# A change to a kernel

A Trainium2 kernel in raw Bass. Each change is traced through the code before it is run; then its result is given, and at the end why.

## The inputs

The reference program's inputs, by name, type and shape:

~~~text
L0_attn_x: float32 [8, 1024, 512]
L0_attn_Wq: float32 [512, 512]
L0_attn_Wk: float32 [512, 512]
L0_attn_Wv: float32 [512, 512]
L0_attn_Wo: float32 [512, 512]
L0_attn_bo: float32 [512]
L0_attn_wk_comp: float32 [16]
L0_attn_wv_comp: float32 [16]
L0_attn_pe: float32 [16, 512]
L0_attn_Wg: float32 [512, 3]
L0_attn_bg: float32 [3]
L0_ffn_base_W: float32 [512, 512]
L0_ffn_base_b: float32 [512]
L0_ffn_shared_A: float32 [16, 512]
L0_ffn_shared_B: float32 [512, 16]
L0_ffn_routed_A: float32 [6, 16, 512]
L0_ffn_routed_B: float32 [6, 512, 16]
L0_ffn_router_W: float32 [6, 512]
L0_ffn_router_b: float32 [6]
L0_c: float32 [8, 512]
L0_wmod: float32 [512, 3072]
~~~

## The kernel

This version passes the check below. Parts that the changes do not touch are left out, as marked.

~~~python
from contextlib import ExitStack
import numpy as np
import concourse.bass as bass
from concourse import mybir
F32 = mybir.dt.float32
F32R = mybir.dt.float32r
BF16 = mybir.dt.bfloat16
U32 = mybir.dt.uint32
ALU = mybir.AluOpType
ACT = mybir.ActivationFunctionType
AX = mybir.AxisListType
P = 128
B, S, D = 8, 1024, 512
NT = S // P
NC = D // P
H, HD = 16, 32
CB, NB = 16, 64
SB, TOPK = 8, 2
NSEL = SB * TOPK
CS = NSEL + NB
E, R = 6, 16
NZ = R + E * R
# ... lines 23 to 26 left out
C_ID, C_ROT, C_BLK, C_TOK, C_IO, C_WM, C_CM, C_END = np.cumsum(
    [0, P, NT * 2 * HD, 2 * (NB - 8) + 8, NT * NSEL, 8, 3 * P, NT * NB]).tolist()
def constants():
# ... lines 30 to 37 left out
    half = HD // 2
# ... lines 39 to 43 left out
    out[:, C_BLK:C_TOK] = np.arange(2 * (NB - 8) + 8)[None] - (NB - 8) == p[:, None] // CB
    out[:, C_TOK:C_IO] = (tok - np.arange(NSEL) % SB).reshape(P, -1)
    out[:, C_IO:C_WM] = np.arange(8)
    return out
N_FIRST = 2
# ... lines 49 to 58 stand in the diff
R_STEPS = 13
QUADS = 3 * NT
FIRST_ORDER = [("Q", 0), ("K", 1), ("QT", 0), ("G", 1), ("Y", 0), ("KT", 0),
               ("H2T", 0), ("Z", 1), ("F", 0), ("ZT", 1), ("V", 1), ("HT", 0)]
SLOT_ORDER = [("Y", 1), ("Q", 0), ("K", 1), ("QT", 0), ("G", 0), ("H2T", 0),
# ... lines 64 to 79 left out
SEGMENTS = {"pro": SETUP_UNITS + HEAD_UNITS + TURN_UNITS,
            "loop": units_of([FIRST_ORDER] + [SLOT_ORDER] * (NT - 2) + [TURN_ORDER]),
            "epi": units_of([END_FIRST_ORDER] + [END_SLOT_ORDER] * (NT - 2) + [LAST_ORDER])}
def m_unit(seg, b, name, t):
    i, bank = next((i, u[2]) for i, u in enumerate(SEGMENTS[seg]) if u[:2] == (name, t))
    before = sum(u[2] == bank for u in SEGMENTS[seg][:i])
    per = {s: sum(u[2] == bank for u in units) for s, units in SEGMENTS.items()}
# ... lines 87 to 92 left out
def group(g):
    return divmod(g, 2)
def head_column(half, j, i):
# ... lines 96 to 101 stand in the diff
    with ExitStack() as ctx:
        def sb(name, shape, dt=F32):
            return ctx.enter_context(nc.sbuf_tensor(name, shape, dt))
# ... lines 105 to 107 left out
        def sem(name):
            return ctx.enter_context(nc.semaphore(name))
        w_hi = sb("w_hi", [P, 3, NC, D], F32R)
        w_lo = sb("w_lo", [P, 3, NC, D], F32R)
        wo_s, wo_lo = sb_shared("wo_s", "wo_lo", [P, NC, D])
        wo_hi = sb("wo_hi", [P, NC, D], F32R)
        wbt_s, wbt_lo = sb_shared("wbt_s", "wbt_lo", [P, NC, D])
        wbt_hi = sb("wbt_hi", [P, NC, D], F32R)
        wa_s = sb("wa_s", [P, NC, NZ + E])
        wb_s = sb("wb_s", [NZ + 1, D])
        wg_s = sb("wg_s", [P, NC, 3])
        cst = sb("cst", [P, C_WM])
        ident = cst[:, C_ID:C_ROT]
# ... lines 121 to 128 left out
        csmask = sb("csmask", [P, NT, CS])
        wcol = sb("wcol", [P, 1])
        blkw = sb("blkw", [P, C_TOK - C_BLK])
        wrow = sb("wrow", [P, CB])
        peT = sb("peT", [P, NC, CB])
# ... lines 134 to 140 stand in the diff
        cT_s = sb("cT_s", [P, NC, B])
        silu = sb("silu", [P, 3, NC, B])
# ... lines 143 to 145 left out
        gbc = sb("gbc", [P, 3, D])
# ... lines 147 to 159 left out
        v_s = sb("v_s", [P, NT, D])
# ... lines 161 to 163 left out
        csv = sb("csv", [P, D])
        csk = sb("csk", [P, NC, CS])
        qs = sb("qs", [P, NC])
        imp = sb("imp", [1, NB])
        top = sb("top", [1, 8])
        topi = sb("topi", [1, 8], U32)
# ... lines 170 to 180 stand in the diff
        wmax = sb("wmax", [P, H])
        wden = sb("wden", [P, 3, H])
        pT = sb("pT", [P, 3, 2, 4, P])
        pT_prev, pT_own, pT_cs = pT[:, 0], pT[:, 1], pT[:, 2]
        aT, aT_lo = sb_shared("aT", "aT_lo", [P, NC, P])
        aT_hi = sb("aT_hi", [P, NC, P], F32R)
        xc = sb("xc", [P, 2, D])
        x1 = sb("x1", [P, D])
# ... lines 189 to 210 left out
        ps_s = ctx.enter_context(nc.psum_tensor("ps_s", [P, 4, 512], F32))
# ... lines 212 to 214 left out
        ps_t = ctx.enter_context(nc.psum_tensor("ps_t", [P, 4, P], F32))
        ps_o = ctx.enter_context(nc.psum_tensor("ps_o", [P, NC, P], F32))
        spare_t = ps_s[:, 0, :].rearrange("p (k n) -> p k n", k=4)
        ps_cv, ps_c = ps_s[:, 1, :], ps_s[:, 2, :]
        d_first, d_rest = sem("d_first"), sem("d_rest")
        d_w = sem("d_w")
        d_wo, d_wf = sem("d_wo"), sem("d_wf")
        d_mod = [sem("d_mod0"), sem("d_mod1")]
# ... lines 223 to 229 stand in the diff
        set_v, set_a, set_g = sem("set_v"), sem("set_a"), sem("set_g")
        m_full = [sem(f"m_full{i}") for i in range(5)]
# ... lines 232 to 235 left out
        tw_full, tc_full = sem("tw_full"), sem("tc_full")
        tw_done, tc_done = sem("tw_done"), sem("tc_done")
        pvw_done, pvc_done = sem("pvw_done"), sem("pvc_done")
        wr_ok = sem("wr_ok")
        cv_full, cv_done = sem("cv_full"), sem("cv_done")
# ... lines 241 to 243 left out
        cs_ok = sem("cs_ok")
        cs_exp = sem("cs_exp")
# ... lines 246 to 252 left out
        c_full, c_done = sem("c_full"), sem("c_done")
# ... lines 254 to 261 stand in the diff
        h2hi_ok, h2lo_ok = sem("h2hi_ok"), sem("h2lo_ok")
        r_ok, r_exp = sem("r_ok"), sem("r_exp")
        modc_ok, moda_ok = sem("modc_ok"), sem("moda_ok")
        whi_ok, wlo_ok = sem("whi_ok"), sem("wlo_ok")
        hhi_ok, hlo_ok = sem("hhi_ok"), sem("hlo_ok")
# ... lines 267 to 274 stand in the diff
            return ps_m[bank], m_done[bank]
# ... lines 276 to 278 left out
        def m_full_at(seg, b, name, t):
            bank, before = m_unit(seg, b, name, t)
            return m_full[bank], before + 2
        def m_done_at(seg, b, name, t):
            bank, before = m_unit(seg, b, name, t)
            return m_done[bank], before + 2
        def parts(t):
            return (0, NSEL), (NSEL, NSEL + blocks_seen(t))
        block = ctx.enter_context(nc.Block())
        @block.sync
        def _(sp):
# ... lines 290 to 303 left out
            def load_xa(T_former, b, t):
                if T_former is not None:
                    sp.wait_ge(rope_ok, 2 * T_former + 2)
                sp.dma_start(xa[:, t % 2, :], x[b, t * P:(t + 1) * P, :]).then_inc(d_xa[t % 2], 16)
            def load_xc(T, b, t):
                if T > 1:
# ... lines 310 to 319 stand in the diff
                sp.dma_start(wbt_s[:], wbt.rearrange("(c p) n -> p c n", p=P)).then_inc(d_wf, 16)
                sp.dma_start(wb_s[0:NZ, :], wb[0:NZ, :]).then_inc(d_wf, 16)
                sp.dma_start(wb_s[NZ:NZ + 1, :], wb[NZ:NZ + 1, :]).then_inc(d_wf, 16)
            load_xa(None, 0, 0)
            for i in range(3):
                sp.dma_start(w_stage[i], wqkv[:, i * D:(i + 1) * D].rearrange("(c p) n -> p c n", p=P)).then_inc(d_wqkv[i], 16)
# ... lines 326 to 342 left out
            def batch(b, a):
# ... lines 344 to 348 left out
                if a:
# ... lines 350 to 359 stand in the diff
            for b in range(B - 1):
                batch(b, True)
            batch(B - 1, False)
            sp.wait_ge(d_out, 16 * (B * NT + 1))
            sp.wait_ge(d_scr, 48)
        @block.tensor
        def _(pe_):
# ... lines 367 to 371 left out
            def mod_rows(i, chunks=range(NC)):
# ... lines 373 to 377 left out
                for c in chunks:
                    mm = pe_.matmul(ps[0:B, :], silu[:, 2, c, :], wm_ring[n % 2][:, c, :], start=(c == 0), stop=(c == NC - 1))
                if chunks[-1] == NC - 1:
                    mm.then_inc(full, 1)
            def mod_columns(name, i):
# ... lines 383 to 386 left out
                for k in range(2):
                    for c in range(NC):
                        n = (k * NC + c) * B
                        mm = pe_.transpose(ps[:, n:n + B], modr[:, k, c * P:(c + 1) * P], ident[0:B, 0:B])
# ... lines 391 to 408 left out
            def project(seg, b, t, name, col, chunks=range(NC)):
# ... lines 410 to 419 left out
                for c in chunks:
                    pe_.matmul(ps[:], h_hi[:, c, :], w_hi[:, col, c, :], start=(c == 0), stop=False)
                    pe_.matmul(ps[:], h_hi[:, c, :], w_lo[:, col, c, :], start=False, stop=False)
                    mm = pe_.matmul(ps[:], h_lo[:, c, :], w_hi[:, col, c, :], start=False, stop=(c == NC - 1))
                if c == NC - 1:
                    mm.then_inc(full, 1)
            def transpose_rot(seg, b, t, T, name, src, n):
# ... lines 427 to 429 left out
                for c in range(NC):
                    mm = pe_.transpose(ps[:, c * P:(c + 1) * P], src[:, c * P:(c + 1) * P], ident)
                mm.then_inc(full, 1)
            def gate_logits(seg, b, t, chunks=range(NC)):
# ... lines 434 to 438 left out
                for c in chunks:
                    mm = pe_.matmul(ps[:, 0:3], hT[:, c, :], wg_s[:, c, :], start=(c == 0), stop=(c == NC - 1))
# ... lines 441 to 462 stand in the diff
                pe_.wait_ge(b_ok, B_STEPS * ba + 3)
                for c in range(NC):
                    mm = pe_.matmul(ps_c[0:1, 0:NB], qs[:, c:c + 1], csk[:, c, NSEL:CS], start=(c == 0), stop=(c == NC - 1))
                mm.then_inc(c_full, 1)
            def spread_positions(ba):
                pe_.wait_ge(c_done, C_UNITS * ba + 2)
# ... lines 469 to 479 stand in the diff
                    pe_.wait_ge(tc_done, 4 * (NT * b + t) + 1)
            def cs_scores(b, t):
# ... lines 482 to 488 stand in the diff
                    for j in range(4):
                        rows = slice(HD * j, HD * j + HD)
                        mm = pe_.matmul(ps_s[:, j, c * CS:c * CS + n], qT[rows, c, t * P:(t + 1) * P], csk[rows, c, 0:n],
                                        start=True, stop=True, skip_group_check=True)
                mm.then_inc(s_full, 1)
            def window_scores(b, t, half):
                quad_free(b, t, half)
                k0, n = ((t - 1) * P, 2 * P) if t else (0, P)
                for i in range(2):
                    for j in range(4):
                        rows = slice(HD * j, HD * j + HD)
                        c = 2 * half + i
                        mm = pe_.matmul(ps_s[:, j, (i + 1) * 2 * P - n:(i + 1) * 2 * P], qT[rows, c, t * P:(t + 1) * P],
                                        kT[rows, c, k0:k0 + n], start=True, stop=True, skip_group_check=True)
                mm.then_inc(s_full, 1)
            def transpose_window(b, t, g):
                n = 4 * (NT * b + t) + g
                half, i = group(g)
# ... lines 507 to 510 left out
                for j in range(4):
                    mm = pe_.transpose(ps_t[:, j, :], pw[:, head_column(half, j, i), :], ident)
                mm.then_inc(tw_full, 1)
            def transpose_cs(b, t, g):
# ... lines 515 to 521 left out
                if former:
# ... lines 523 to 531 stand in the diff
                    cols = slice(P * c + HD * j, P * c + HD * j + HD)
                    mm = pe_.matmul(ps_o[HD * j:HD * j + HD, c, :], src[0:rows, cols], probs[0:rows, j, :], start=start, stop=stop,
                                    skip_group_check=True)
                return mm
            def window_values(b, t, g):
# ... lines 537 to 542 left out
                if t:
                    pe_.wait_ge(tw_done, 2 * n + 2)
                    add_values(g, v_s[:, t - 1, :], pT_prev[:, g % 2], True, False)
                pe_.wait_ge(tw_done, 2 * n + 3)
                add_values(g, v_s[:, t, :], pT_own[:, g % 2], False, False).then_inc(pvw_done, 1)
# ... lines 548 to 561 stand in the diff
            def output_low(seg, b, t, chunks=range(NC)):
                ps, full = m_target(seg, b, "Y", t)
                if chunks[0] == 0:
                    pe_.wait_ge(alo_ok, NT * b + t + 2)
                for c in chunks:
                    mm = pe_.matmul(ps[:], aT_lo[:, c, :], wo_hi[:, c, :], start=False, stop=(c == NC - 1))
                if c == NC - 1:
                    mm.then_inc(full, 1)
            def transpose_h2(seg, b, t):
# ... lines 571 to 573 left out
                for c in range(NC):
                    mm = pe_.transpose(ps[:, c * P:(c + 1) * P], xc[:, t % 2, c * P:(c + 1) * P], ident)
                mm.then_inc(full, 1)
            def lora_down(seg, b, t):
# ... lines 578 to 580 left out
                for c in range(NC):
                    mm = pe_.matmul(ps[:, 0:NZ + E], h2T[:, c, :], wa_s[:, c, :], start=(c == 0), stop=(c == NC - 1))
                mm.then_inc(full, 1)
            def transpose_z(seg, b, t):
                pe_.wait_ge(*m_free_at(seg, b, "ZT", t))
                ps, full = m_target(seg, b, "ZT", t)
                pe_.wait_ge(r_ok, R_STEPS * (NT * b + t + 1) + 1)
                pe_.transpose(ps[0:NZ + 1, 0:P], zr[:, :], ident).then_inc(full, 1)
            def feed(seg, b, t, chunks=range(NC)):
                ps, _ = m_target(seg, b, "F", t)
                if chunks[0] == 0:
# ... lines 592 to 599 stand in the diff
                ps, _ = m_target(seg, b, "F", t)
                if chunks[0] == 0:
                    pe_.wait_ge(h2lo_ok, NT * b + t + 2)
                for c in chunks:
                    pe_.matmul(ps[:], h2_lo[:, c, :], wbt_hi[:, c, :], start=False, stop=False)
# ... lines 605 to 612 stand in the diff
                Ta = NT * ba + t
# ... lines 614 to 705 left out
            def turn(seg, b):
# ... lines 707 to 730 left out
                transpose_window(ba, 0, 1)
# ... lines 732 to 738 stand in the diff
                    transpose_h2(seg, b, t)
# ... lines 740 to 746 left out
                spread_positions(ba)
# ... lines 748 to 754 stand in the diff
                    feed(seg, b, t, [1])
# ... lines 756 to 875 left out
        def _(act):
# ... lines 877 to 910 left out
            def h_scaled(seg, b, t, name, dst, mod, mod_sem, mod_count):
                act.wait_ge(*m_full_at(seg, b, name, t))
                ps, done = m_bank(seg, b, name, t)
# ... lines 914 to 925 left out
            def copy_v(seg, b, t):
                act.wait_ge(*m_full_at(seg, b, "V", t))
                ps, done = m_bank(seg, b, "V", t)
                act.activation(v_s[:, t, :], ps[:], ACT.Copy).then_inc(done, 1)
            def copy_qT(seg, b, t):
                act.wait_ge(*m_full_at(seg, b, "QT", t))
                ps, done = m_bank(seg, b, "QT", t)
                act.activation(qT[:, :, t * P:(t + 1) * P], ps[:].rearrange("p (c n) -> p c n", c=NC), ACT.Copy,
                               scale=float(SCALE)).then_inc(done, 1)
            def copy_kT(seg, b, t):
                act.wait_ge(*m_full_at(seg, b, "KT", t))
                ps, done = m_bank(seg, b, "KT", t)
                act.activation(kT[:, :, t * P:(t + 1) * P], ps[:].rearrange("p (c n) -> p c n", c=NC), ACT.Copy
                               ).then_inc(done, 1)
            def gate_exp(Ta):
                act.wait_ge(g_ok, G_STEPS * Ta + 2)
                act.activation(gl[:, 3:6], gl[:, 0:3], ACT.Exp, bias=gl[:, 6:7], accum_out=gl[:, 7:8]).then_inc(g_exp, 1)
# ... lines 943 to 952 stand in the diff
                    act.wait_ge(tw_full, 4 * T + 1)
                for j in range(4):
                    if j % 2 == 0:
                        act.wait_ge(wmax_ok, 4 * T + 2 * half + j // 2 + 2)
# ... lines 957 to 968 left out
            def copy_z(seg, b, t):
                act.wait_ge(*m_full_at(seg, b, "Z", t))
                ps, done = m_bank(seg, b, "Z", t)
                act.wait_ge(r_ok, R_STEPS * (NT * b + t) + 1)
                act.activation(zs[:, :], ps[:, 0:NZ + E], ACT.Copy).then_inc(done, 1)
            def router_exp(b, t):
                T = NT * b + t
                act.wait_ge(r_ok, R_STEPS * T + 3)
                act.activation(ro[:, 8:14], ro[:, 0:6], ACT.Exp, bias=ro[:, 6:7], accum_out=ro[:, 7:8]).then_inc(r_exp, 1)
            def copy_zT(seg, b, t):
                act.wait_ge(*m_full_at(seg, b, "ZT", t))
                ps, done = m_bank(seg, b, "ZT", t)
                act.activation(zT[:, :], ps[0:NZ + 1, 0:P], ACT.Copy).then_inc(done, 1)
            def probs_copy(b, t, g):
                n = 4 * (NT * b + t) + g
# ... lines 984 to 990 stand in the diff
                act.activation(aT_hi[:], ps_o[:], ACT.Copy).then_inc(ahi_ok, 1)
                act.activation(aT[:], ps_o[:], ACT.Copy).then_inc(o_done, 1)
# ... lines 993 to 1014 stand in the diff
                Ta = NT * ba + t
# ... lines 1016 to 1021 left out
                probs_copy(b, 0, 3)
# ... lines 1023 to 1029 stand in the diff
                probs_copy(b, 1, 0)
                probs_copy(b, 1, 1)
                copy_kT(seg, b, t)
                probs_copy(b, 1, 2)
                h_scaled(seg, b, t, "H2T", h2T, mod_c, modc_ok, b + 1)
# ... lines 1035 to 1069 left out
            def turn(seg, b):
# ... lines 1071 to 1079 left out
                if c2:
                    h_scaled(seg, b, t, "H2T", h2T, mod_c, modc_ok, b + 1)
                    split_h2(seg, b, t)
                copy_v(seg, b, t)
                if c2:
# ... lines 1085 to 1097 stand in the diff
                seg, b, Ta = "pro", 0, t
                mod_part(t)
                h_scaled(seg, b, t + 1, "HT", hT, mod_a, moda_ok, 1)
                gate_exp(t)
                split_h(seg, b, t + 1, t + 1, t)
# ... lines 1103 to 1108 stand in the diff
                probs_copy(b, 0, 0)
                window_exp(b, 1, 0)
                probs_copy(b, 0, 1)
                probs_copy(b, 0, 2)
                window_norm(b, 1, 0)
# ... lines 1114 to 1120 stand in the diff
                probs_copy(b, 1, 1)
                h_scaled(seg, b, t, "H2T", h2T, mod_c, modc_ok, b + 1)
# ... lines 1123 to 1168 left out
            for b in range(B - 1):
# ... lines 1170 to 1172 left out
                turn("loop", b)
            end_first("epi", B - 1)
            for s in range(2, NT):
                end_slot("epi", B - 1, s)
            last("epi", B - 1)
# ... lines 1178 to 1185 stand in the diff
            gp.wait_ge(set_g, SETUP_G + 1)
            def deviation_a(Ta):
# ... lines 1188 to 1195 left out
            def cs_subtract(b, t):
                T = NT * b + t
                gp.wait_ge(cs_ok, CS_STEPS * T + 4)
                for w, (lo, hi) in enumerate(parts(t)):
                    v = css[:, :, lo:hi]
                    gp.tensor_tensor(v, v, cm[:, w, :].unsqueeze(2).broadcast_to([P, H, hi - lo]), ALU.subtract
                                     ).then_inc(cs_shift, 1)
# ... lines 1203 to 1230 stand in the diff
            def lower_h2(b, t):
                gp.wait_ge(h2hi_ok, NT * b + t + 2)
                gp.tensor_tensor(h2_lo[:], h2T[:], h2_hi[:], ALU.subtract).then_inc(h2lo_ok, 1)
            def split_h(Ta):
                gp.wait_ge(hhi_ok, Ta + 2)
                gp.tensor_tensor(h_lo[:], hT[:], h_hi[:], ALU.subtract).then_inc(hlo_ok, 1)
# ... lines 1237 to 1243 stand in the diff
                gp.tensor_tensor(ra[:].rearrange("p (c m k) -> p c m k", c=NC, k=CB),
                                 kT[:, :, t * P:(t + 1) * P].rearrange("p c (m k) -> p c m k", k=CB),
                                 wrow[:].unsqueeze(1).unsqueeze(1).broadcast_to([P, NC, P // CB, CB]), ALU.mult
                                 ).then_inc(ckp_ok, 1)
            def first_slot(seg, b):
                t, ba = 0, b + 1
                Ta = NT * ba + t
# ... lines 1251 to 1261 stand in the diff
                lower_h2(b, t)
# ... lines 1263 to 1278 left out
            def turn(seg, b):
# ... lines 1280 to 1289 left out
                if c2:
# ... lines 1291 to 1299 stand in the diff
                rotate(seg, b, t, t, "K", kr)
                split_h(t + 1)
# ... lines 1302 to 1315 stand in the diff
            def end_slot(seg, b, s):
# ... lines 1317 to 1347 left out
        def _(dve):
            steps = [0]
            def setup(ins):
                steps[0] += 1
                ins.then_inc(set_v, 1)
                dve.wait_ge(set_v, steps[0] + 1)
# ... lines 1354 to 1362 left out
            def tables():
                setup(dve.tensor_copy(ident_b[:], ident))
                setup(dve.tensor_copy(later[:], masks[:, 0:P]))
                setup(dve.tensor_copy(keep_own[:], masks[:, P:2 * P]))
                setup(dve.tensor_copy(keep_prev[:], masks[:, 2 * P:3 * P]))
                setup(dve.memset(low[:], NEG))
                setup(dve.tensor_copy(csmask[:, :, NSEL:CS], masks[:, 3 * P:].rearrange("p (t n) -> p t n", t=NT)))
# ... lines 1370 to 1375 stand in the diff
                dve.wait_ge(*m_full_at("pro", 0, f"MOD{i}", 0))
                ps, done = m_bank("pro", 0, f"MOD{i}", 0)
                dve.tensor_copy(gpart[0], ps[0:B, :]).then_inc(done, 1)
                dve.wait_ge(*m_done_at("pro", 0, f"MOD{i}", 0))
                setup(dve.tensor_scalar(gpart[1], gpart[0], 0.0, 2.0, ALU.is_ge, ALU.mult))
# ... lines 1381 to 1411 left out
                dve.wait_ge(d_xa[tile_a % 2], 16 * (4 * (b + 1 if seg == "loop" else b) + tile_a // 2 + 1))
# ... lines 1413 to 1419 left out
            def rope(seg, b, t, name):
# ... lines 1421 to 1432 left out
                for e in range(2):
                    half = HD // 2
                    w = rot[:, t, HD + e * half:HD + (e + 1) * half].unsqueeze(1).broadcast_to([P, H, half])
                    ins = dve.tensor_tensor(r4[:, :, :, e], q4[:, :, :, 1 - e], w, ALU.mult)
# ... lines 1437 to 1474 left out
            def split_probs(b, t, g):
# ... lines 1476 to 1483 left out
                dve.copy_predicated(pT_own[:, g % 2], keep_own[:].unsqueeze(1).broadcast_to([P, 4, P]), ps_t[:]
                                    ).then_inc(tw_done, 1 if t else 2)
            def cs_mask(b, t):
# ... lines 1487 to 1493 stand in the diff
                                            ps_s[:, 2 * p:2 * p + 2, 0:4 * CS].rearrange("p j (c n) -> p j c n", c=4)[:, :, :, 0:n],
                                            mask, ALU.add)
                ins.then_inc(s_done, 1)
            def cs_max(b, t):
# ... lines 1498 to 1500 left out
                for w, (lo, hi) in enumerate(parts(t)):
                    dve.tensor_reduce(cm[:, w, :], css[:, :, lo:hi], AX.X, ALU.max).then_inc(cs_ok, 1)
                dve.wait_ge(cs_ok, base + 3)
                dve.tensor_scalar(cm[:], cm[:], FLOOR, None, ALU.max).then_inc(cs_ok, 1)
# ... lines 1505 to 1513 stand in the diff
                dve.reciprocal(cden[:, 2:4, :], cden[:, 0:2, :]).then_inc(cs_ok, 1)
                dve.wait_ge(cs_ok, base + 8)
                for w, g in ((2, 1), (3, 0)):
                    dve.tensor_scalar(cden[:, w, :], cden[:, w, :], gates[:, t, g:g + 1], None, ALU.mult).then_inc(cs_ok, 1)
            def residual(seg, b, t):
# ... lines 1519 to 1529 stand in the diff
                base = R_STEPS * T
# ... lines 1531 to 1533 left out
                if part == 0:
                    dve.wait_ge(*m_done_at(seg, b, "Z", t))
                    dve.tensor_tensor(logit, zs[:, NZ:NZ + E], rb_s[:], ALU.add).then_inc(r_ok, 1)
# ... lines 1537 to 1559 left out
                dve.scalar_tensor_tensor(out=chosen, in0=chosen, scalar=norm, in1=e, op0=ALU.mult, op1=ALU.mult
                                         ).then_inc(r_ok, 1)
                dve.wait_ge(r_ok, base + 13)
                dve.tensor_tensor(zr[:, R:NZ].rearrange("p (e r) -> p e r", e=E),
                                  zs[:, R:NZ].rearrange("p (e r) -> p e r", e=E),
                                  chosen.unsqueeze(2).broadcast_to([P, E, R]), ALU.mult).then_inc(r_ok, 1)
            def final(seg, b, t):
# ... lines 1567 to 1574 stand in the diff
            def sum_keys(Ta, t):
                dve.wait_ge(ckp_ok, Ta + 2)
                nb = P // CB
                dve.tensor_reduce(ckn[:, :, nb * t:nb * t + nb], ra[:].rearrange("p (c m k) -> p c m k", c=NC, k=CB),
                                  AX.X, ALU.add).then_inc(ckr_ok, 1)
# ... lines 1580 to 1789 left out
def kernel(L0_attn_x, L0_attn_Wq, L0_attn_Wk, L0_attn_Wv, L0_attn_Wo, L0_attn_bo, L0_attn_wk_comp, L0_attn_wv_comp,
# ... lines 1791 to 1816 left out
    ins = {k: nc.dram_tensor(f"{k}_in", a.shape, mybir.dt.from_np(a.dtype), kind="ExternalInput").ap()
           for k, a in arrays.items()}
    gscr = nc.dram_tensor("gate_rows", [3, B, D], F32, kind="Internal").ap()
# ... lines 1820 to 1823 left out
~~~

## The check

Each version is built for the chip and then run in the instruction-level simulator with its race detector on. The run must end, and the outputs must be finite and agree with the reference within bounds. A version can fail by a data race, a semaphore race, a deadlock, NaN or inf, wrong values, a read of memory that it has not written, or a refusal by the build. The simulator fills memory that was never written with NaN and refuses most reads of bytes that still belong to an earlier tile.

## Change 1, to the kernel above

~~~diff
--- before.py
+++ after.py
@@ -49,10 +49,10 @@
 N_REST = 1 + P // CB + 7
 MODS = (0, 1, 2, 5, 3, 4)
 SILU_STEPS = 3
-C_UNITS = 3
-GUARD_STEPS = 3 + 6 + 5 + 8 + 1
+C_UNITS = 2
+GUARD_STEPS = 3 + 6 + 6 + 8 + 1
 SETUP_V = GUARD_STEPS + 2
-SETUP_G = 6
+SETUP_G = 4
 CS_STEPS = 9
 G_STEPS = 3
 B_STEPS = 5 + 5 * TOPK
@@ -96,6 +96,8 @@
     return (half * 4 + j) * 2 + i
 def blocks_seen(t):
     return (t + 1) * (P // CB)
+def value_strip(t):
+    return divmod(NSEL + t * (P // CB), 32)
 def t_spare(t, g):
     return t > 0
 def program(nc, x, wqkv, wo, wbt, wa, wb, cT, wmod, bo, bg, rb, wcomp, pe, pet, wg, const, gscr, out):
@@ -134,7 +136,7 @@
         pewT = sb("pewT", [P, NC])
         ckn = sb("ckn", [P, NC, NB])
         pe_s = sb("pe_s", [P, D])
-        pew = sb("pew", [P, NB])
+        pew = sb("pew", [P, NSEL + 32])
         bg_s = sb("bg_s", [P, 3])
         rb_s = sb("rb_s", [P, E])
         ones = sb("ones", [1, P])
@@ -170,11 +172,10 @@
         pos = sb("pos", [1, 2])
         posb = sb("posb", [P, 2])
         held = sb("held", [P, 1])
-        onehot = sb("onehot", [P, TOPK, NSEL])
+        onehot = sb("onehot", [P, TOPK, 32])
         v_tiles = [ra, rbf]
         tokj = sb("tokj", [P, TOPK, SB])
         css = sb("css", [P, H, CS])
-        csp = sb("csp", [P, H, P])
         cm = sb("cm", [P, 2, H])
         cden = sb("cden", [P, 4, H])
         pw = sb("pw", [P, H, P])
@@ -223,7 +224,7 @@
         d_xa = [sem("d_xa0"), sem("d_xa1")]
         d_xc = [sem("d_xc0"), sem("d_xc1")]
         d_scr = sem("d_scr")
-        d_gbc = sem("d_gbc")
+        d_gbc = [sem(f"d_gbc{i}") for i in range(3)]
         d_out = sem("d_out")
         d_wqkv = [sem(f"d_wqkv{j}") for j in range(3)]
         started = sem("started")
@@ -254,8 +255,7 @@
         ckp_ok = sem("ckp_ok")
         ckr_ok = sem("ckr_ok")
         b_ok = sem("b_ok")
-        xb_ok = sem("xb_ok")
-        wo_ok, wf_ok, wb_ok = sem("wo_ok"), sem("wf_ok"), sem("wb_ok")
+        xb_ok, x1_ok, f_ok = sem("xb_ok"), sem("x1_ok"), sem("f_ok")
         wohi_ok, wolo_ok = sem("wohi_ok"), sem("wolo_ok")
         wfhi_ok, wflo_ok = sem("wfhi_ok"), sem("wflo_ok")
         ahi_ok, alo_ok = sem("ahi_ok"), sem("alo_ok")
@@ -267,8 +267,8 @@
         credited = (set_v, set_a, set_g, *m_full, *m_done, s_full, s_done, merged, tw_full, tc_full, tw_done,
                     tc_done, pvw_done, pvc_done, wr_ok, cv_full, cv_done, o_done,
                     wmax_ok, wn_ok, cs_ok, cs_exp, cs_shift, cs_norm, lna, lnc, lnap, lncp, rope_ok, qsum_ok, g_ok, g_exp,
-                    c_full, c_done, ckp_ok, ckr_ok, b_ok, xb_ok, wo_ok, wf_ok, r_ok, r_exp, modc_ok, moda_ok,
-                    whi_ok, wlo_ok, hhi_ok, hlo_ok, wb_ok, wohi_ok, wolo_ok, wfhi_ok, wflo_ok, ahi_ok, alo_ok,
+                    c_full, c_done, ckp_ok, ckr_ok, b_ok, xb_ok, x1_ok, f_ok, r_ok, r_exp, modc_ok, moda_ok,
+                    whi_ok, wlo_ok, hhi_ok, hlo_ok, wohi_ok, wolo_ok, wfhi_ok, wflo_ok, ahi_ok, alo_ok,
                     h2hi_ok, h2lo_ok)
         def m_bank(seg, b, name, t):
             bank, _ = m_unit(seg, b, name, t)
@@ -310,10 +310,14 @@
                     sp.wait_ge(d_out, 16 * T)
                 sp.dma_start(xc[:, t % 2, :], x[b, t * P:(t + 1) * P, :]).then_inc(d_xc[t % 2], 16)
             def load_gates(b):
-                sp.wait_ge(xb_ok, NT * b + 1)
-                sp.wait_ge(d_scr, 16 * 3)
-                for i in range(3):
-                    sp.dma_start(gbc[:, i, :], gscr[i, b, :].partition_broadcast(P)).then_inc(d_gbc, 16)
+                if b:
+                    sp.wait_ge(xb_ok, NT * b + 1)
+                else:
+                    sp.wait_ge(d_scr, 16 * 3)
+                for i in (2, 0, 1):
+                    if b and i < 2:
+                        sp.wait_ge(*m_done_at("loop", b - 1, ("Y", "F")[i], NT - 1))
+                    sp.dma_start(gbc[:, i, :], gscr[i, b, :].partition_broadcast(P)).then_inc(d_gbc[i], 16)
             def load_out():
                 sp.dma_start(wo_s[:], wo.rearrange("(c p) n -> p c n", p=P)).then_inc(d_wo, 16)
             def load_feed():
@@ -350,10 +354,6 @@
                     load_xa(NT * (b + 1) + NT - 2, (b + 2) % B, 0)
                     load_xc(NT * (b + 1), b + 1, 0)
                     load_gates(b + 1)
-                    sp.wait_ge(*m_full_at("loop", b, "Y", NT - 1))
-                    load_out()
-                    sp.wait_ge(*m_full_at("loop", b, "F", NT - 1))
-                    load_feed()
                     load_xc(NT * (b + 1) + 1, b + 1, 1)
             load_xc(0, 0, 0)
             load_xc(1, 0, 1)
@@ -441,22 +441,20 @@
                 if c == NC - 1:
                     mm.then_inc(full, 1)
             def compress(seg, b, ba, tiles):
-                half, per = NT // 2, NB // 2
-                strip = [ps_cv[NB + per * k:NB + per * (k + 1), :] for k in range(2)]
                 if tiles[0] == 0:
                     pe_.wait_ge(cv_done, ba + 1)
                     pe_.wait_ge(s_done, QUADS * ba + quad(0, 1) + 2)
-                    for k in range(2):
-                        pe_.matmul(strip[k], pew[:, 0:per], pe_s[:, :], start=True, stop=False, skip_group_check=True)
+                    for k in range(3):
+                        at = NSEL if k else 0
+                        pe_.matmul(ps_cv[32 * k:32 * k + 32, :], pew[:, at:at + 32], pe_s[:, :], start=True, stop=False,
+                                   skip_group_check=True)
                 for t in tiles:
-                    if t == half - 1:
+                    if t == NT - 1:
                         pe_.wait_ge(*m_done_at(seg, b, "V", NT - 1))
-                    off = NB - 8 - 8 * t
-                    for k in range(2):
-                        mm = pe_.matmul(strip[k], blkw[:, off:off + per], v_s[:, half * k + t, :], start=False,
-                                        stop=(t == half - 1), skip_group_check=True)
-                if t == half - 1:
-                    mm.then_inc(cv_full, 1)
+                    k, row = value_strip(t)
+                    off = NB - 8 - row
+                    pe_.matmul(ps_cv[32 * k:32 * k + 32, :], blkw[:, off:off + 32], v_s[:, t, :], start=False,
+                               stop=(t in (5, 7)), skip_group_check=True)
             def importance(ba):
                 pe_.wait_ge(s_done, QUADS * ba + quad(0, 1) + 2)
                 pe_.wait_ge(c_done, C_UNITS * ba + 1)
@@ -469,11 +467,11 @@
                 pe_.wait_ge(b_ok, B_STEPS * ba + 6)
                 pe_.matmul(ps_c[:, 0:2], ones[:, :], pos[:, :], start=True, stop=True).then_inc(c_full, 1)
             def select_values(ba):
-                pe_.wait_ge(c_done, C_UNITS * ba + 3)
                 pe_.wait_ge(b_ok, B_STEPS * ba + 5 + 3 * TOPK + 1)
                 for j, v_tile in enumerate(v_tiles):
-                    mm = pe_.matmul(ps_c[0:NSEL, :], onehot[:, j, :], v_tile[:, :], start=(j == 0), stop=(j == TOPK - 1))
-                mm.then_inc(c_full, 1)
+                    mm = pe_.matmul(ps_cv[0:32, :], onehot[:, j, :], v_tile[:, :], start=False, stop=(j == TOPK - 1),
+                                    skip_group_check=True)
+                mm.then_inc(cv_full, 1)
             def quad_free(b, t, what):
                 pe_.wait_ge(s_done, QUADS * b + quad(t, what) + 1)
                 if quad(t, what) % 3 == 0 and t != 1:
@@ -482,7 +480,7 @@
                 quad_free(b, t, "cs")
                 if t == 0:
                     pe_.wait_ge(cv_done, b + 2)
-                    pe_.wait_ge(c_done, C_UNITS * b + 4)
+                    pe_.wait_ge(c_done, C_UNITS * b + 3)
                     pe_.wait_ge(b_ok, B_STEPS * (b + 1) + 1)
                 n = NSEL + blocks_seen(t)
                 for c in range(NC):
@@ -523,9 +521,9 @@
                     pe_.wait_ge(tc_done, 4 * (NT * b + t) + former[-1] + 2)
                 pe_.wait_ge(cs_norm, 2 * (NT * b + t) + 3)
                 dst = spare_t if spare_bank else ps_t
-                rows = P - NB + blocks_seen(t)
+                rows = NSEL + blocks_seen(t)
                 for j in range(4):
-                    mm = pe_.transpose(dst[0:rows, j, :], csp[:, NC * j + g, 0:rows], ident)
+                    mm = pe_.transpose(dst[0:rows, j, :], css[:, NC * j + g, 0:rows], ident)
                 mm.then_inc(tc_full, 1)
             def add_values(c, src, probs, start, stop, rows=P):
                 for j in range(4):
@@ -548,14 +546,14 @@
             def cs_values(b, t, g):
                 n = 4 * (NT * b + t) + g
                 pe_.wait_ge(tc_done, n + 2)
-                add_values(g, csv, pT_cs[:, g % 2], False, True, P - NB + blocks_seen(t)).then_inc(pvc_done, 1)
+                add_values(g, csv, pT_cs[:, g % 2], False, True, NSEL + blocks_seen(t)).then_inc(pvc_done, 1)
             def output(seg, b, t, chunks=range(NC)):
                 ps, _ = m_target(seg, b, "Y", t)
                 if chunks[0] == 0:
                     pe_.wait_ge(*m_free_at(seg, b, "Y", t))
                     pe_.wait_ge(ahi_ok, NT * b + t + 2)
-                    if t == 0:
-                        pe_.wait_ge(wolo_ok, NC * (b + 1) + 1)
+                    if t == 0 and b == 0:
+                        pe_.wait_ge(wolo_ok, NC + 1)
                 for c in chunks:
                     pe_.matmul(ps[:], aT_hi[:, c, :], wo_hi[:, c, :], start=(c == 0), stop=False)
                     pe_.matmul(ps[:], aT_hi[:, c, :], wo_lo[:, c, :], start=False, stop=False)
@@ -592,8 +590,8 @@
                     pe_.wait_ge(*m_free_at(seg, b, "F", t))
                     pe_.wait_ge(h2hi_ok, NT * b + t + 2)
                 for c in chunks:
-                    if t == 0:
-                        pe_.wait_ge(wflo_ok, NC * b + c + 2)
+                    if t == 0 and b == 0:
+                        pe_.wait_ge(wflo_ok, c + 2)
                     pe_.matmul(ps[:], h2_hi[:, c, :], wbt_hi[:, c, :], start=(c == 0), stop=False)
                     pe_.matmul(ps[:], h2_hi[:, c, :], wbt_lo[:, c, :], start=False, stop=False)
             def feed_low(seg, b, t, chunks=range(NC)):
@@ -605,8 +603,8 @@
             def feed_up(seg, b, t):
                 ps, full = m_target(seg, b, "F", t)
                 pe_.wait_ge(*m_done_at(seg, b, "ZT", t))
-                if t == 0:
-                    pe_.wait_ge(wb_ok, b + 2)
+                if t == 0 and b == 0:
+                    pe_.wait_ge(d_wf, 48)
                 pe_.matmul(ps[:], zT[:, :], wb_s[:, :], start=False, stop=True).then_inc(full, 1)
             def first_slot(seg, b):
                 t, ba = 0, b + 1
@@ -732,7 +730,7 @@
                 transpose_rot(seg, b, t, Ta, "QT", ra, 1)
                 project(seg, b, t, "K", 1, [3])
                 window_values(ba, 0, 0)
-                compress(seg, b, ba, [0, 1])
+                compress(seg, b, ba, [0, 2, 6, 1, 3])
                 transpose_rot(seg, b, t, Ta, "KT", kr, 2)
                 project(seg, b, t, "V", 2, [0, 1])
                 if c2:
@@ -748,7 +746,7 @@
                 transpose_window(ba, 0, 3)
                 if c2:
                     feed(seg, b, t, [0])
-                compress(seg, b, ba, [2, 3])
+                compress(seg, b, ba, [4, 5, 7])
                 window_values(ba, 0, 1)
                 select_values(ba)
                 if c2:
@@ -943,10 +941,8 @@
             def cs_exps(b, t):
                 T = NT * b + t
                 act.wait_ge(cs_shift, 2 * T + 3)
-                act.wait_ge(tc_full, 4 * T + 1)
-                act.activation(csp[:, :, 0:NSEL], css[:, :, 0:NSEL], ACT.Exp).then_inc(cs_exp, 1)
-                n = blocks_seen(t)
-                act.activation(csp[:, :, P - NB:P - NB + n], css[:, :, NSEL:NSEL + n], ACT.Exp).then_inc(cs_exp, 1)
+                v = css[:, :, 0:NSEL + blocks_seen(t)]
+                act.activation(v, v, ACT.Exp).then_inc(cs_exp, 1)
             def window_exp(b, t, half):
                 T = NT * b + t
                 if half == 0:
@@ -984,7 +980,7 @@
                 act.wait_ge(tc_full, n + 2)
                 if g >= 2 or t > 0:
                     act.wait_ge(pvc_done, n)
-                rows = P - NB + blocks_seen(t)
+                rows = NSEL + blocks_seen(t)
                 act.activation(pT_cs[0:rows, g % 2], (spare_t if t_spare(t, g) else ps_t)[0:rows], ACT.Copy).then_inc(tc_done, 1)
             def copy_out(b, t):
                 act.wait_ge(pvc_done, 4 * (NT * b + t) + 5)
@@ -993,22 +989,19 @@
             def split_h2(seg, b, t):
                 act.wait_ge(*m_done_at(seg, b, "H2T", t))
                 act.activation(h2_hi[:], h2T[:], ACT.Copy).then_inc(h2hi_ok, 1)
-            def round_out(b):
-                for c in range(NC):
-                    act.wait_ge(wo_ok, NC * b + c + 2)
-                    act.activation(wo_hi[:, c, :], wo_s[:, c, :], ACT.Copy).then_inc(wohi_ok, 1)
-            def round_feed(b):
-                for c in range(NC):
-                    act.wait_ge(wf_ok, NC * b + c + 2)
-                    act.activation(wbt_hi[:, c, :], wbt_s[:, c, :], ACT.Copy).then_inc(wfhi_ok, 1)
+            def round_part(t):
+                for k in range(2 * t - 4, 2 * t - 2):
+                    if 0 <= k < NC:
+                        act.wait_ge(d_wo, 16)
+                        act.activation(wo_hi[:, k, :], wo_s[:, k, :], ACT.Copy).then_inc(wohi_ok, 1)
+                    elif NC <= k < 2 * NC:
+                        act.wait_ge(d_wf, 48)
+                        act.activation(wbt_hi[:, k - NC, :], wbt_s[:, k - NC, :], ACT.Copy).then_inc(wfhi_ok, 1)
             def copy_cv(ba):
                 act.wait_ge(cv_full, ba + 2)
-                act.activation(csv[P - NB:P, :], ps_cv[NB:P, :], ACT.Copy).then_inc(cv_done, 1)
-            def copy_selv(ba):
-                act.wait_ge(c_full, C_UNITS * ba + 4)
-                act.activation(csv[0:NSEL, :], ps_c[0:NSEL, :], ACT.Copy).then_inc(c_done, 1)
+                act.activation(csv[0:CS, :], ps_cv[0:CS, :], ACT.Copy).then_inc(cv_done, 1)
             def store(seg, b, t):
-                act.wait_ge(*m_done_at(seg, b, "F", t))
+                act.wait_ge(f_ok, NT * b + t + 2)
                 act.dma_start(out[b, t * P:(t + 1) * P, :], xc[:, t % 2, :]).then_inc(d_out, 16)
             def first_slot(seg, b):
                 t, ba = 0, b + 1
@@ -1023,7 +1016,6 @@
                 copy_qT(seg, b, t)
                 copy_out(b, 0)
                 window_norm(b, 1, 0)
-                round_feed(b)
                 gate_exp(Ta)
                 cs_exps(b, 1)
                 window_norm(b, 1, 1)
@@ -1085,13 +1077,11 @@
                     copy_z(seg, b, t)
                     router_exp(b, t)
                 copy_cv(ba)
-                copy_selv(ba)
                 if c2:
                     copy_zT(seg, b, t)
                 gate_exp(Ta)
                 h_scaled(seg, b, t + 1, "HT", hT, mod_a, moda_ok, ba + 2)
                 split_h(seg, b, t + 1, Ta + 1, t)
-                round_out(ba)
                 if c2:
                     store(seg, b, t)
             def head(t):
@@ -1103,6 +1093,7 @@
                 copy_v(seg, b, t)
                 copy_kT(seg, b, t)
                 copy_qT(seg, b, t)
+                round_part(t)
             def end_first(seg, b):
                 t = 0
                 cs_exps(b, 0)
@@ -1114,7 +1105,6 @@
                 probs_copy(b, 0, 3)
                 window_exp(b, 1, 1)
                 copy_out(b, 0)
-                round_feed(b)
                 window_norm(b, 1, 1)
                 cs_exps(b, 1)
                 probs_copy(b, 1, 0)
@@ -1178,8 +1168,6 @@
         @block.gpsimd
         def _(gp):
             gp.memset(power[:], -0.5).then_inc(set_g, 1)
-            gp.memset(csp[:], 0.0).then_inc(set_g, 1)
-            gp.memset(csv[:], 0.0).then_inc(set_g, 1)
             gp.memset(onehot[:], 0.0).then_inc(set_g, 1)
             gp.memset(ones[:], 1.0).then_inc(set_g, 1)
             gp.memset(zr[:], 1.0).then_inc(set_g, 1)
@@ -1203,28 +1191,19 @@
             def cs_normalise(b, t):
                 T = NT * b + t
                 gp.wait_ge(cs_ok, CS_STEPS * T + CS_STEPS + 1)
-                for lo, n, w in ((0, NSEL, 2), (P - NB, blocks_seen(t), 3)):
-                    v = csp[:, :, lo:lo + n]
-                    gp.tensor_tensor(v, v, cden[:, w, :].unsqueeze(2).broadcast_to([P, H, n]), ALU.mult
+                for w, (lo, hi) in enumerate(parts(t)):
+                    v = css[:, :, lo:hi]
+                    gp.tensor_tensor(v, v, cden[:, 2 + w, :].unsqueeze(2).broadcast_to([P, H, hi - lo]), ALU.mult
                                      ).then_inc(cs_norm, 1)
-            def scale_out(b):
-                gp.wait_ge(d_wo, 16 * (b + 1))
-                gp.wait_ge(d_gbc, 16 * (3 * b + 3))
-                for c in range(NC):
-                    gp.tensor_tensor(wo_s[:, c, :], wo_s[:, c, :], gbc[:, 0, :], ALU.mult).then_inc(wo_ok, 1)
-            def scale_feed(b):
-                gp.wait_ge(d_wf, 48 * (b + 1))
-                for c in range(NC):
-                    gp.tensor_tensor(wbt_s[:, c, :], wbt_s[:, c, :], gbc[:, 1, :], ALU.mult).then_inc(wf_ok, 1)
-                gp.tensor_tensor(wb_s[:, :], wb_s[:, :], gbc[0:NZ + 1, 1, :], ALU.mult).then_inc(wb_ok, 1)
-            def lower_out(b):
-                for c in range(NC):
-                    gp.wait_ge(wohi_ok, NC * b + c + 2)
-                    gp.tensor_tensor(wo_lo[:, c, :], wo_s[:, c, :], wo_hi[:, c, :], ALU.subtract).then_inc(wolo_ok, 1)
-            def lower_feed(b):
-                for c in range(NC):
-                    gp.wait_ge(wfhi_ok, NC * b + c + 2)
-                    gp.tensor_tensor(wbt_lo[:, c, :], wbt_s[:, c, :], wbt_hi[:, c, :], ALU.subtract).then_inc(wflo_ok, 1)
+            def lower_part(t):
+                for k in range(2 * t - 4, 2 * t - 2):
+                    if 0 <= k < NC:
+                        gp.wait_ge(wohi_ok, k + 2)
+                        gp.tensor_tensor(wo_lo[:, k, :], wo_s[:, k, :], wo_hi[:, k, :], ALU.subtract).then_inc(wolo_ok, 1)
+                    elif NC <= k < 2 * NC:
+                        c = k - NC
+                        gp.wait_ge(wfhi_ok, c + 2)
+                        gp.tensor_tensor(wbt_lo[:, c, :], wbt_s[:, c, :], wbt_hi[:, c, :], ALU.subtract).then_inc(wflo_ok, 1)
             def lower_a(b, t):
                 gp.wait_ge(o_done, NT * b + t + 2)
                 gp.tensor_tensor(aT_lo[:], aT[:], aT_hi[:], ALU.subtract).then_inc(alo_ok, 1)
@@ -1237,7 +1216,7 @@
             def residual_in(b, t):
                 gp.wait_ge(d_xc[t % 2], 16 * (4 * b + t // 2 + 1))
                 if t == 0:
-                    gp.wait_ge(d_gbc, 16 * (3 * b + 3))
+                    gp.wait_ge(d_gbc[2], 16 * (b + 1))
                 gp.tensor_tensor(xc[:, t % 2, :], xc[:, t % 2, :], gbc[:, 2, :], ALU.add).then_inc(xb_ok, 1)
             def weigh_keys(seg, b, t, Ta):
                 gp.wait_ge(*m_done_at(seg, b, "KT", t))
@@ -1251,11 +1230,9 @@
                 cs_normalise(b, 0)
                 residual_in(b, t)
                 rotate(seg, b, t, Ta, "Q", ra)
-                scale_feed(b)
                 cs_subtract(b, 1)
                 rotate(seg, b, t, Ta, "K", kr)
                 lower_a(b, 0)
-                lower_feed(b)
                 cs_normalise(b, 1)
                 deviation_c(NT * b + t)
                 weigh_keys(seg, b, t, Ta)
@@ -1291,9 +1268,7 @@
                     deviation_c(NT * b + t)
                     lower_h2(b, t)
                 weigh_keys(seg, b, t, Ta)
-                scale_out(ba)
                 cs_subtract(ba, 0)
-                lower_out(ba)
             def head(t):
                 seg, b, Ta = "pro", 0, t
                 rotate(seg, b, t, t, "Q", ra)
@@ -1302,14 +1277,13 @@
                 weigh_keys(seg, b, t, t)
                 if t + 2 < NT:
                     deviation_a(t + 2)
+                lower_part(t)
             def end_first(seg, b):
                 t = 0
                 cs_normalise(b, 0)
                 residual_in(b, t)
-                scale_feed(b)
                 lower_a(b, 0)
                 cs_subtract(b, 1)
-                lower_feed(b)
                 cs_normalise(b, 1)
                 deviation_c(NT * b + t)
                 lower_h2(b, t)
@@ -1370,6 +1344,7 @@
                 setup(dve.tensor_scalar(blkw[:], cst[:, C_BLK:C_TOK], wcol[:], None, ALU.mult))
                 setup(dve.memset(pew[:], 1.0))
                 setup(dve.tensor_scalar(pew[:], pew[:], wcol[:], None, ALU.mult))
+                setup(dve.memset(pew[:, 0:NSEL], 0.0))
                 setup(dve.tensor_tensor(peT[:], peT[:], wrow[:].unsqueeze(1).broadcast_to([P, NC, CB]), ALU.mult))
                 setup(dve.tensor_reduce(pewT[:], peT[:], AX.X, ALU.add))
             def gate_rows(k, i):
@@ -1487,7 +1462,7 @@
                 T = NT * b + t
                 n = NSEL + blocks_seen(t)
                 dve.wait_ge(s_full, QUADS * b + quad(t, "cs") + 2)
-                dve.wait_ge(cs_exp, 2 * T + 1)
+                dve.wait_ge(tc_full, 4 * T + 1)
                 mask = csmask[:, t, 0:n].unsqueeze(1).unsqueeze(1).broadcast_to([P, 2, 4, n])
                 for p in range(2):
                     ins = dve.tensor_tensor(css[:, 8 * p:8 * p + 8, 0:n].rearrange("p (j c) n -> p j c n", j=2),
@@ -1505,9 +1480,9 @@
             def cs_factor(b, t):
                 T = NT * b + t
                 base = CS_STEPS * T
-                dve.wait_ge(cs_exp, 2 * T + 3)
-                for w, (lo, n) in enumerate(((0, NSEL), (P - NB, blocks_seen(t)))):
-                    dve.tensor_reduce(cden[:, w, :], csp[:, :, lo:lo + n], AX.X, ALU.add).then_inc(cs_ok, 1)
+                dve.wait_ge(cs_exp, T + 2)
+                for w, (lo, hi) in enumerate(parts(t)):
+                    dve.tensor_reduce(cden[:, w, :], css[:, :, lo:hi], AX.X, ALU.add).then_inc(cs_ok, 1)
                 dve.wait_ge(cs_ok, base + 6)
                 dve.tensor_scalar(cden[:, 0:2, :], cden[:, 0:2, :], 1e-30, None, ALU.max).then_inc(cs_ok, 1)
                 dve.wait_ge(cs_ok, base + 7)
@@ -1519,11 +1494,14 @@
                 T = NT * b + t
                 dve.wait_ge(*m_full_at(seg, b, "Y", t))
                 ps, done = m_bank(seg, b, "Y", t)
-                if t:
-                    dve.wait_ge(*m_done_at(seg, b, "F", t - 1))
+                if t == 0:
+                    dve.wait_ge(d_gbc[0], 16 * (b + 1))
+                dve.wait_ge(f_ok, T + 1)
+                dve.tensor_tensor(x1[:], ps[:], gbc[:, 0, :], ALU.mult).then_inc(done, 1)
+                dve.wait_ge(*m_done_at(seg, b, "Y", t))
                 dve.wait_ge(xb_ok, T + 2)
-                dve.tensor_tensor(x1[:], ps[:], xc[:, t % 2, :], ALU.add).then_inc(done, 1)
-                dve.wait_ge(*m_done_at(seg, b, "Y", t))
+                dve.tensor_tensor(x1[:], x1[:], xc[:, t % 2, :], ALU.add).then_inc(x1_ok, 1)
+                dve.wait_ge(x1_ok, T + 2)
                 ln_stats(x1[:], stc, mvc, vec, lnc, T)
             def router(seg, b, t, part):
                 T = NT * b + t
@@ -1567,8 +1545,12 @@
                 T = NT * b + t
                 dve.wait_ge(*m_full_at(seg, b, "F", t))
                 ps, done = m_bank(seg, b, "F", t)
+                if t == 0:
+                    dve.wait_ge(d_gbc[1], 16 * (b + 1))
                 dve.wait_ge(d_out, 16 * (T + 1))
-                dve.tensor_tensor(xc[:, t % 2, :], ps[:], x1[:], ALU.add).then_inc(done, 1)
+                dve.tensor_tensor(xc[:, t % 2, :], ps[:], gbc[:, 1, :], ALU.mult).then_inc(done, 1)
+                dve.wait_ge(*m_done_at(seg, b, "F", t))
+                dve.tensor_tensor(xc[:, t % 2, :], xc[:, t % 2, :], x1[:], ALU.add).then_inc(f_ok, 1)
             def split_low(Ta):
                 dve.wait_ge(hhi_ok, Ta + 2)
                 dve.tensor_tensor(h_lo[:], hT[:], h_hi[:], ALU.subtract).then_inc(hlo_ok, 1)
~~~

### Trace

1. Hunks in order.
- Constants: C_UNITS 3→2, a setup count +1, SETUP_G 6→4; `value_strip` is new.
- Buffers: `pew` [P,48], `onehot` [P,2,32], `csp` gone.
- Semaphores: `d_gbc` split in three; `x1_ok`, `f_ok` new; `xb_ok` kept; `wo_ok`, `wf_ok`, `wb_ok` gone.
- SP: `load_gates` reordered, per-batch weight reloads removed.
- PE: `compress` over three 32-row strips, `select_values` into `ps_cv`, `transpose_cs` from `css`, once-only weight waits.
- ACT: in-place exp, `round_part`, `copy_cv` of 80 rows, `copy_selv` gone, `store` on `f_ok`.
- GpSimd: two memsets and the scalings gone, `lower_part` new.
- DVE: one extra setup, `cs_mask` wait, `cs_factor` ranges, gates multiplied in `residual` and `final`.

2. Setup counts. GpSimd issued power, csp, csv, onehot, ones and zr, six; four remain, and SETUP_G is 4. `tables` gains `setup(dve.memset(pew[:, 0:NSEL], 0.0))`, and one term rises from 5 to 6. Both agree.

3. Are the value strips right? Rows are 16+8t. t=0 gives (0,16), t=1 (0,24), t=2 (1,0), t=5 (1,24), t=6 (2,0), t=7 (2,8). With `off = 56 - row`, column j of the slice holds the weight where j - row == p//16, the right eight rows. The largest slice end is 56+32=88 of 120 columns. `pew` at 0 gives 16 zero and 16 weight columns; at 16 it gives 32 weight columns. So rows 0–15 start at zero, rows 16–79 start with the position term, and rows 80–95 are not copied. Widths and indices agree.

4. Do the accumulation flags hold? Three `start=True` matmuls go to quadrants 0, 1 and 2 of one bank. The Trainium skill's PSUM page says the clear covers the bank times the quadrants written, so none disturbs another. The orders [0,2,6,1,3] and [4,5,7] put tile 5 last in strip 1 and tile 7 last in strip 2. Strip 0 stays open for `select_values`, which adds two products with `start=False`. Columns 16–31 of `onehot` are memset to zero and add zero to compressed rows. The writer of the one-hot columns is left out; only a write past column 15 would disturb this.

5. Is each `v_s` tile ready when read? Tile 7 is last, behind `m_done_at(seg, b, "V", NT - 1)`. Tile 6 moves into the first group, ahead of that wait. Its copy belongs to the slot before the turn, while the turn has already projected Q and K through banks whose reuse needs `m_free_at`. The bank of V in SLOT_ORDER is left out, so the exact closing wait is unseen. Nothing printed shows a race; some risk stays.

6. Compression counters. Per batch, importance and position spreading now make two `c_full` and two `c_done`. The waits are 2ba+1, 2ba+2, and 2b+3 in `cs_scores`; with one initial credit, 2b+3 is both units of batch b+1's preparation. `select_values` lost its `c_done` wait, but it no longer writes `ps_c`. Its target was acquired by `compress` through `cv_done` and `s_done`. `cv_full` rises once, after selection, and `copy_cv` waits ba+2. `cs_scores` waits `cv_done` b+2 before reusing that bank.

7. Who protects `ra` and `rbf` after selection? The next Q projection follows `select_values` on PE, and rope needs its result. The Trainium skill's TensorE page states matmuls complete in program order, so m_full for Q covers the selection reads.

8. `css` in place. DVE writes it, GpSimd subtracts, ACT exponentiates, DVE sums, GpSimd normalises, PE transposes. Exp waits `cs_shift` 2T+3, both subtractions. `cs_factor` waits `cs_exp` T+2; for T=0 that is 2, credit plus one. Transposes wait `cs_norm` 2T+3. The next mask waits `tc_full` 4T+1, exactly four transposes per former tile; T=1 gives 5. Head order `NC*j+g` matches `(j c)`. Rows 24 to 80 agree between `css`, `pT_cs` and `csv`, all written before reading; the removed zeros covered only the former gap.

9. Can the new DVE wait make a cycle? For t other than 1, `quad_free` makes the first quad of a tile wait `tc_done` 4(NT·b+t)+1, so scores reaching DVE already follow the former transposes if the cs quad comes after. For t=1 that wait is skipped. A `cs_mask(b,1)` issued ahead of `split_probs(b,0,3)` could block. The DVE slot order is left out. ACT's `cs_exps(b, 1)` stands after `probs_copy(b, 0, 3)` in `end_first`, consistent with a late mask. No cycle is demonstrated.

10. Once-only weights. `round_part(t)` takes k=0,1 at t=2, 2,3 at t=3, then feed chunks at t=4 and 5. `lower_part` waits k+2 and c+2, the exact ACT counts with a credit. `wolo_ok` ends at 5, the NC+1 wait; `wflo_ok` meets c+2. `wo_lo` overlays `wo_s` and is written elementwise over its own input; the rounding read is ordered by `wohi_ok`. `feed_up` waits all 48 of `d_wf`. The initial load calls are in left-out SP lines: should they sit behind a load that waits on later heads, head(2) would hang. That placement is unseen.

11. Moving gates after the matmuls. Column scaling of `wo` equals scaling Y; scaling all of `wbt` and `wb_s`, bias row included, equals scaling F. `gbc[:, 2]` still enters unscaled through `residual_in`. The algebra holds.

12. Gate reload. For b=1, gate 2 waits `xb_ok` 9, all eight residual inputs. Gate 0 waits Y of tile 7 done, now incremented by the multiply reading `gbc[:, 0]`; gate 1 likewise on F. Consumers wait 16(b+1) on their own semaphore, so no completion mixes with another's. Gate 2 goes first, so tile 0's input is not held behind the others. The `xc` load behind it needed stored output of tile 7 anyway.

13. `residual` and `final`. T=0 waits `f_ok` 1, the credit; T=8 waits 9, eight finals. The multiply has one PSUM input, legal on VectorE. The add waits its own m_done, then `x1_ok` T+2 precedes the statistics. `final` writes `xc` after F is full, thus after the h2 transpose, and adds `x1` after m_done. `store` waits `f_ok` T+2, the finished sum rather than the product. Same-engine read-after-write is guarded in both.

14. Weighing: no certain fault appears. The riskiest new access is the selection added into quadrant 0 of `ps_cv` beside compressed rows; `pew` zeros, the 32-column one-hot and `cv_full` after `select_values` close it. Remaining doubts, by weight, are a hang from unseen load placement or mask order, then a race on tile 6. A pass is the forecast.

Verdict before the run: it passes the check (chance of passing: 73 in 100).

### Result

The version passed the check.

## Why change 1 passed

A near version failed with a semaphore race:

~~~text
SemaphoreRace: Activation (I-17633) increments semaphore 115:d_out from 32 to 48 and is not ordered after SP (I-173)'s wait for it >= 32, which can be met by Activation (I-17546) (incremented it to 32) and also by this update: on hardware the wait may pass after either.
~~~

From that version to this one:

~~~diff
--- before.py
+++ after.py
@@ -1548,4 +1548,5 @@
                 if t == 0:
                     dve.wait_ge(d_gbc[1], 16 * (b + 1))
+                dve.wait_ge(d_out, 16 * (T + 1))
                 dve.tensor_tensor(xc[:, t % 2, :], ps[:], gbc[:, 1, :], ALU.mult).then_inc(done, 1)
                 dve.wait_ge(*m_done_at(seg, b, "F", t))
~~~

The change could most easily have broken in `final`, where `dve.wait_ge(d_out, 16 * (T + 1))` looks idle: `xc` has two slots, so it guards no bytes of the neighbouring store.

Its job is to keep stores apart. `d_out` starts with a credit of 16, as the closing wait `16 * (B * NT + 1)` shows, and each `store` adds 16. `load_xc` waits `16 * T`, so for T=2 SP waits for 32, which should mean that store 0 has landed.

With the line, `final` of tile 1 waits for 32 before its multiply. Its add then raises `f_ok` to 3, and `store` waits `NT * b + t + 2` = 3. Store 1 therefore begins only after store 0 finished.

The near version lacks only that line. `f_ok` then orders store 1 after tile 1's sum but neither after store 0 nor after SP's wait for 32. The message names this: I-17546 brings `d_out` to 32, I-17633 takes it to 48, and SP's wait for 32 can be met by either.

The deciding rule is the message's; the Trainium skill's DMA page agrees, warning that two DMAs in flight on one semaphore can satisfy a wait early. The kernel before the change had the same wait ahead of its single add, with `store` behind F's `done`. A chip run of either version is not run.

The trace in hindsight. The forecast was right. Steps 2 to 4, 8 and 11 to 13 carried it, but step 13 follows `f_ok` and never mentions the `d_out` wait in `final`, the line the near version shows to be needed.

Step 6 is false in "both units of batch b+1's preparation": with one credit and two units per batch, 2b+3 is reached by batch b's own units, counting from 0.

Steps 4, 5, 9 and 10 left points on lines not printed: the one-hot writer, V's bank, mask order and load placement. The pass settles for the simulator that none of them hung, raced or gave wrong values there.

To carry over. When a change moves a DMA store behind a new semaphore, check that something still orders the next store on the same counter after the earlier one has landed, or after each wait that counts only up to the earlier one, even if no buffer needs that order.
